# A change to a kernel

A Trainium2 kernel in raw Bass. Each change is traced through the code before it is run; then its result is given, and at the end why.

## The inputs

From the reference program:

~~~python
kernel_name = 'mk_lm_tower_d1_tok_ids256_r4_24edc1'
~~~

The reference program's inputs, by name, type and shape:

~~~text
x: int32 [64, 128]
fside_BS_t: float32 [64, 128]
L0_tok_weight: float32 [64, 256]
L0_attn_Wq: float32 [64, 512]
L0_attn_Wk: float32 [64, 512]
L0_attn_Wv: float32 [64, 512]
L0_attn_Wo: float32 [512, 64]
L0_ffn_router_w1: float32 [64, 32]
L0_ffn_router_b1: float32 [32]
L0_ffn_router_w2: float32 [32, 6]
L0_ffn_router_b2: float32 [6]
L0_ffn_expert_w1: float32 [6, 64, 64]
L0_ffn_expert_b1: float32 [6, 64]
L0_ffn_expert_w2: float32 [6, 64, 64]
L0_ffn_expert_b2: float32 [6, 64]
L0_ffn_expert_w3: float32 [6, 64, 64]
L0_ffn_expert_b3: float32 [6, 64]
~~~

## The kernel

This version passes the check below. Parts that the changes do not touch are left out, as marked.

~~~python
from contextlib import ExitStack
import concourse.bass as bass
from concourse import mybir
F32 = mybir.dt.float32
F32R = mybir.dt.float32r
BF16 = mybir.dt.bfloat16
I32 = mybir.dt.int32
ALU = mybir.AluOpType
ACT = mybir.ActivationFunctionType
AX = mybir.AxisListType
P = 128
D = 64
HEADS = 8
NV = 256
VK = NV // P
NB = 64
S = 128
E = 6
PAIRS = E // 2
EPS = 1e-5
SCALE = float(D) ** 0.5
CG = 8
NG = NV // CG
FB = 16
NF = D // FB
UG = 8
UNITS = NF * NG // UG
UPF = NG // UG
GS_RING, G2_RING, BD_RING = 3, 4, 3
UH = UG // 2
NC = 16
BH = NB // 2
HEAD_ORDER = (0, 2, 4, 6, 1, 3, 5, 7)
T_BANKS = (2, 3, 4, 0)
BANK_ORDER = (0, 2, 1, 3)
QT = 4
TB = 8
STEPS = NB // TB
TOK = TB * S
HT = TOK // 2
RT = 15
LAG = 2
RING = 4
H_RING = 5
C_ID, C_IOTA, C_MASK, C_SEL, C_BM, C_TIE, C_CA, C_CB, C_END = (
    0, 128, 130, 138, 138 + 192, 334, 370, 370 + NC, 370 + 2 * NC)
A_BITS, B_BITS = 0x33, 0xCC
def home(r, m):
    return 4 * (m // 2) + 2 * r + m % 2
def build(nc, x_flat, x_t, consts, tab, wk, wqt, wvt, wo, rw1, rb1, rw2, rb2,
          w1, b1, w2, b2, w3, b3, out):
    vo_dram = nc.dram_tensor("vo_scratch", (NV, HEADS, D), F32, kind="Internal").ap()
    gate_dram = nc.dram_tensor("gate_scratch", (RING, E, TOK), F32, kind="Internal").ap()
    ids_dram = nc.dram_tensor("ids_scratch", (1, NB * S), BF16, kind="Internal").ap()
    with ExitStack() as ctx:
        def sem(name):
            return ctx.enter_context(nc.semaphore(name))
        def sb(name, shape, dt=F32, where=ctx):
            return where.enter_context(nc.sbuf_tensor(name, shape, dt))
        PS = ctx.enter_context(nc.psum_tensor("PS", [P, 8, 512], F32))
        cst = sb("cst", [P, C_END])
        ident = cst[:, C_ID:C_ID + P]
        table = sb("table", [P, VK, D])
        xt_i = sb("xt_i", [P, NB], I32)
# ... lines 65 to 70 left out
        W1s = sb("W1s", [P, E * D])
        b1_s, nb2_s = sb("b1_s", [P, 2, PAIRS]), sb("nb2_s", [P, PAIRS])
        W2s = sb("W2s", [P, PAIRS, 2, D])
        W3s = sb("W3s", [P, PAIRS, D])
        BB = sb("BB", [D, 2, D], F32R)
        mhalf = sb("mhalf", [P, TB])
        xb = [sb(f"xb{i}", [P, TOK], BF16) for i in range(2)]
        att = ExitStack()
        A = sb("A", [P, NG // 2, NV], F32, att)
        VOr = sb("VOr", [P, NG // 2, D], F32, att)
        BD = [sb(f"BD{i}", [P, UH, QT, FB], F32, att) for i in range(BD_RING)]
        ids_i, ids_b = sb("ids_i", [NB, S], I32, att), sb("ids_b", [NB, S], BF16, att)
        b2_s = sb("b2_s", [P, PAIRS], F32, att)
        b3_s = sb("b3_s", [D, D], F32, att)
        b3f = sb("b3f", [D, D], F32, att)
        b3hi, b3lo = sb("b3hi", [D, D], F32R, att), sb("b3lo", [D, D], F32, att)
        b3t = sb("b3t", [D, 2, D], F32, att)
        selb2 = sb("selb2", [P, PAIRS, D], F32, att)
        lnt = sb("lnt", [P, 6, VK], F32, att)
        nT = sb("nT", [P, NV], F32, att)
# ... lines 91 to 103 left out
        WVO = sb("WVO", [P, HEADS, D], F32, setup)
        VOs = sb("VOs", [P, VK, HEADS * D], F32, setup)
        kT = sb("kT", [P, 4, NV], F32, setup)
        TS = sb("TS", [P, NG, CG, HEADS], F32, setup)
# ... lines 108 to 113 left out
        OH = [sb(f"OH{i}", [P, VK, TOK], BF16) for i in range(2)]
# ... lines 115 to 119 left out
        st = sb("st", [P, 4, TB])
        X2 = [sb(f"X2{i}", [P, HT]) for i in range(RING)]
        RH = sb("RH", [P, TOK // 4])
        lg = sb("lg", [P, TB, E])
        lead, beats = sb("lead", [P, TB, E, E]), sb("beats", [P, TB, E, E])
        rank = sb("rank", [P, TB, E])
        ex, second, g1, both = (sb(n, [P, TB, E]) for n in ("ex", "second", "g1", "both"))
        gate = sb("gate", [P, TB, E])
        rt = sb("rt", [P, 8, TB])
        GT = [sb(f"GT{i}", [TB * E, P]) for i in range(2)]
        WB = [sb(f"WB{i}", [P, PAIRS, TOK]) for i in range(RING)]
        GG = [sb(f"GG{i}", [D, HT]) for i in range(RING)]
        GP = sb("GP", [D, HT], F32R)
        H1 = [sb(f"H1{q}", [P, TOK]) for q in range(PAIRS)]
        H2g = [sb(f"H2g{q}", [P, TOK]) for q in range(PAIRS)]
        OT = sb("OT", [P, HT])
        Y = [sb(f"Y{i}", [P, TB, D]) for i in range(2)]
# ... lines 137 to 151 left out
        x_ld = [sem(f"x_ld{i}") for i in range(2)]
        oh_b, h_ps, h_sb = sem("oh_b"), sem("h_ps"), sem("h_sb")
        rem_ok, mid_ok, lo_ok, cut_dve, cut_pool = (sem(n) for n in ("rem_ok", "mid_ok", "lo_ok", "cut_dve", "cut_pool"))
        ln_dve, ln_act, ln_pool = sem("ln_dve"), sem("ln_act"), sem("ln_pool")
        x_ps, x_sb, rh_ps, rh_sb = (sem(n) for n in ("x_ps", "x_sb", "rh_ps", "rh_sb"))
        rl_ps, rt_dve, ex_act, gate_ready, gt_ps, gt_sb = (sem(n) for n in (
            "rl_ps", "rt_dve", "ex_act", "gate_ready", "gt_ps", "gt_sb"))
        gate_st = [sem(f"gate_st{i}") for i in range(2)]
        wb_ld = [[sem(f"wb_ld{i}{q}") for q in range(PAIRS)] for i in range(RING)]
        gg_ld = [sem(f"gg_ld{i}") for i in range(RING)]
        gg_zero, gp_hi, gp_ready = sem("gg_zero"), sem("gp_hi"), sem("gp_ready")
        l1_ps, h1_sb, l2_ps, h2_sb, l3_ps, ot_sb, y_ps, y_sb = (sem(n) for n in (
            "l1_ps", "h1_sb", "l2_ps", "h2_sb", "l3_ps", "ot_sb", "y_ps", "y_sb"))
        y_st = [sem(f"y_st{i}") for i in range(2)]
        B_G, B_LG, B_O, B_OT = 0, 4, 4, 6
        B_H, B_X, B_L1, B_L2, B_Y = 0, 1, 3, 5, 7
        def x_load(eng, i):
            eng.dma_start(xb[i % 2][:], ids_dram[:, i * TOK:(i + 1) * TOK].broadcast_to([P, TOK]))\
               .then_inc(x_ld[i % 2], 16)
        def send_unit(eng, n):
            half = n // 2
            if half == 2 and n % 2 == 0:
                eng.wait_ge(cnt_ld, 32)
            if half >= G2_RING and n % 2 == 0:
                eng.wait_ge(o_ps, 4 * ((half - G2_RING) // 2 + 1))
            for m in BANK_ORDER:
                eng.wait_ge(gs_dve if m >= 2 else gs_act, 2 * n + m % 2 + 1)
                first = home(n % 2, m)
                eng.dma_start(G2[half % G2_RING][first::8, :, :],
                              Gs[n % GS_RING][:, m, :]).then_inc(sent[n % GS_RING][m], 16)
        def bank_sent(eng, n, m):
            eng.wait_ge(sent[n % GS_RING][m], 16 * (n // GS_RING + 1))
        def part_of(tab, i):
            return tab[:, :, i * TB:(i + 1) * TB, :].rearrange("p k b f -> p k (b f)")
        def upper(ap):
            return ap.bitcast(BF16).rearrange("p k b (f two) -> p k b f two", two=2)[:, :, :, :, 1]
        def last_of(ap, i):
            return ap[:, :, i * TB:(i + 1) * TB, (NF - 1) * FB:]
        def two_banks(b):
            return PS[:, b:b + 2, :].rearrange("p b n -> p (b n)")
        def l2_bank(q):
            return B_X if q == 2 else B_L2
        def contraction_after(n):
            fg, r = divmod(n, UPF)
            if fg == 0 or r < 2:
                return ()
            m = 4 * (fg - 1) + 2 * (r - 2)
            return (m, m + 1)
        def o_bank(m):
            return B_O + m % 2 if m < 4 * NF - 2 else B_G + m % 2
        def over(ap, n):
            return ap.unsqueeze(2).broadcast_to([ap.shape[0], ap.shape[1], n])
        def head_pair(ap, b):
            h = HEAD_ORDER[2 * b]
            return ap[:, :, :, h:h + 3:2].rearrange("p g c h -> p h g c")
        block = ctx.enter_context(nc.Block())
        @block.sync
        def _(sp):
# ... lines 210 to 239 left out
            x_load(sp, 3)
            for i in range(STEPS + LAG):
                if i < STEPS:
                    if i + 4 < STEPS:
                        sp.wait_ge(oh_b, VK * (i + 3))
                        x_load(sp, i + 4)
                    sp.wait_ge(gt_sb, i + 1)
                    if i >= RING:
                        for q in range(PAIRS):
                            sp.wait_ge(wb_ld[i % RING][q], 32 * (i // RING))
                        sp.wait_ge(gg_ld[i % RING], 128 * (i // RING))
                    sp.dma_start(gate_dram[i % RING].rearrange("e (t k) -> t e k", k=S),
                                 GT[i % 2][:]).then_inc(gate_st[i % 2], 16)
                    sp.wait_ge(gate_st[i % 2], 16 * (i // 2 + 1))
                    if i >= RING:
                        sp.wait_ge(h2_sb, PAIRS * (i - RING + 1))
                        sp.wait_ge(gp_ready, i - RING + 1)
                    for q in range(PAIRS):
                        for e in range(2):
                            src = gate_dram[i % RING][2 * q + e:2 * q + e + 1].broadcast_to([D, TOK])
# ... lines 260 to 262 left out
                    for w in range(2):
                        for u in range(2):
                            for z in range(2):
                                sp.dma_start(
                                    GG[i % RING][32 * w + 12 * u + 6 * z:32 * w + 12 * u + 6 * z + 6, :],
                                    gate_dram[i % RING][:, u * HT:(u + 1) * HT],
                                ).then_inc(gg_ld[i % RING], 16)
                if i >= LAG:
                    s = i - LAG
                    sp.wait_ge(y_sb, s + 1)
                    sp.dma_start(out[s * TB:(s + 1) * TB].rearrange("t p f -> p t f"),
                                 Y[s % 2][:]).then_inc(y_st[s % 2], 16)
            for i in range(2):
                sp.wait_ge(y_st[i], 16 * (STEPS // 2))
        @block.gpsimd
        def _(pool):
            pool.memset(mhalf[:], -0.5).then_inc(const_ready, 1)
            for u in range(2):
                pool.dma_start(W2s[u * D:(u + 1) * D].rearrange("h q e f -> h (q e) f"),
                               w2.rearrange("e h f -> h e f")).then_inc(ld_w2, 16)
            pool.wait_ge(ln0, 4)
            pool.tensor_scalar(lnt[:, 2, :], lnt[:, 1, :], 1.0 / D, EPS, ALU.mult, ALU.add).then_inc(ln0_pool, 1)
            pool.wait_ge(ln0_pool, 1)
            pool.wait_ge(const_ready, 1)
            pool.tensor_tensor(lnt[:, 3, :], lnt[:, 2, :], mhalf[:, 0:VK], ALU.pow).then_inc(ln0_pool, 1)
            for n in range(UNITS):
                send_unit(pool, n)
            pool.wait_ge(o_ps, NF * 4)
            pool.wait_ge(h_tab, NF * 4 * VK)
            for i in range(RING):
                pool.memset(GG[i][:], 0.0).then_inc(gg_zero, 1)
            def cut(i):
                pool.tensor_tensor(rem_s[1][:], last_of(Htab[:], i), last_of(upper(Htab[:]), i), ALU.subtract)\
                    .then_inc(cut_pool, 1)
                pool.wait_ge(cut_pool, 3 * i - 2)
                pool.tensor_copy(last_of(Hmid[:], i), rem_s[1][:]).then_inc(cut_pool, 1)
                pool.wait_ge(cut_pool, 3 * i - 1)
                pool.tensor_tensor(last_of(Hlo[:], i), rem_s[1][:], last_of(Hmid[:], i), ALU.subtract)\
                    .then_inc(cut_pool, 1)
            def normalise(i):
                pool.wait_ge(ln_dve, 4 * i + 3)
                pool.wait_ge(cut_pool, 3 * min(i + 1, STEPS - 1))
                if i - 2 >= LAG:
                    pool.wait_ge(gp_ready, i - 1 - LAG)
                pool.tensor_scalar(st[:, 2, :], st[:, 1, :], EPS, None, ALU.add).then_inc(ln_pool, 1)
                pool.wait_ge(ln_pool, 2 * i + 1)
                pool.tensor_tensor(st[:, 3, :], st[:, 2, :], mhalf[:], ALU.pow).then_inc(ln_pool, 1)
            pool.wait_ge(gg_zero, RING)
            cut(1)
            normalise(0)
            pool.wait_ge(ln_pool, 2)
            cut(2)
            for i in range(STEPS + LAG):
                s = i - LAG
                if i + 1 < STEPS:
                    normalise(i + 1)
                if s >= 0:
                    pool.wait_ge(gp_hi, s + 1)
                    if i + 1 < STEPS:
                        pool.wait_ge(ln_pool, 2 * (i + 2))
                    elif s >= 1:
                        pool.wait_ge(gp_ready, s)
                    pool.tensor_tensor(GP[32:D], GG[s % RING][32:D], GP[32:D].bitcast(F32), ALU.subtract)\
                        .then_inc(gp_ready, 1)
                if i + 3 < STEPS:
                    if s >= 0:
                        pool.wait_ge(gp_ready, s + 1)
                    else:
                        pool.wait_ge(ln_pool, 2 * (i + 2))
                    cut(i + 3)
        @block.scalar
        def _(act):
# ... lines 335 to 342 left out
            act.wait_ge(nT_ps, 1)
            act.activation(nT[:], PS[:, 6, 0:NV], ACT.Copy).then_inc(nT_sb, 1)
            act.wait_ge(wvo_ps, 1)
            for odd in range(2):
                act.activation(WVO[:, odd::2, :], PS[:, 5 + 2 * odd, 0:4 * D].rearrange("p (h o) -> p h o", o=D),
                               ACT.Copy).then_inc(wvo_sb, 1)
            for k in range(VK):
                act.wait_ge(vo_ps, k + 1)
                act.activation(VOs[:, k, :], PS[:, 6 + k, :], ACT.Copy).then_inc(vo_sb, 1)
            for b, n in ((0, 1), (1, 3)):
                act.wait_ge(t_ps, n)
                act.activation(head_pair(TS[:], b),
                               PS[:, T_BANKS[b], :].rearrange("p (h g c) -> p h g c", h=2, c=CG), ACT.Copy)\
                   .then_inc(t_act, 1)
            for r in range(UPF):
# ... lines 358 to 360 left out
            def o_evac(m):
                act.wait_ge(o_ps, m + 1)
                if m >= 2:
                    act.wait_ge(ot_ps, m - 1)
                act.activation(O1[m % 2][:], PS[:, o_bank(m), :], ACT.Relu).then_inc(o_sb, 1)
            def middle(q, k):
                act.wait_ge(rem_ok, VK * q + k + 1)
                act.activation(Hmid[:, k, :, q * FB:(q + 1) * FB], rem[:, k], ACT.Copy).then_inc(mid_ok, 1)
            for n in range(UNITS):
                for j in (0, 1):
                    if n >= GS_RING:
                        bank_sent(act, n - GS_RING, j)
                    act.wait_ge(g_ps, QT * n + BANK_ORDER.index(j) + 1)
                    act.activation(Gs[n % GS_RING][:, j, :], PS[:, B_G + j, :], ACT.Copy).then_inc(gs_act, 1)
                if n % UPF in (1, 2) and n > 2 * UPF:
                    middle(n // UPF - 2, n % UPF - 1)
                for m in contraction_after(n):
                    o_evac(m)
            for k in range(VK):
                middle(NF - 2, k)
            for m in range(4 * (NF - 1), 4 * NF):
                o_evac(m)
            def relu1(s, q):
                act.wait_ge(l1_ps, PAIRS * s + q + 1)
                if s >= 1:
                    act.wait_ge(l2_ps, PAIRS * (s - 1) + q + 1)
                for u in range(2):
                    ins = act.activation(H1[q][:, u * HT:(u + 1) * HT], PS[:, B_L1 + u, :], ACT.Relu,
                                         bias=b1_s[:, u, q:q + 1])
                ins.then_inc(h1_sb, 1)
            def take_h(i):
                act.wait_ge(h_ps, i + 1)
                if i >= H_RING:
                    act.wait_ge(y_sb, i - H_RING + 1)
                act.activation(H2[i % H_RING][:].rearrange("p t f -> p (t f)"), PS[:, B_H, :], ACT.Copy)\
                   .then_inc(h_sb, 1)
            def gates_hi(s):
                act.wait_ge(gg_ld[s % RING], 128 * (s // RING + 1))
                if s >= 1:
                    act.wait_ge(l3_ps, s)
                act.activation(GP[:], GG[s % RING][:], ACT.Copy).then_inc(gp_hi, 1)
            def squares(i):
                act.wait_ge(ln_dve, 4 * i + 2)
                act.activation(sq[:], xc[:], ACT.Square, scale=1.0 / SCALE).then_inc(ln_act, 1)
            def rows_out(i):
                act.wait_ge(x_ps, i + 1)
                if i >= RING:
                    act.wait_ge(l1_ps, PAIRS * (i - RING + 1))
                act.activation(X2[i % RING][:], PS[:, B_X, :], ACT.Copy).then_inc(x_sb, 1)
            act.wait_ge(ld_b, 48)
            act.wait_ge(ld_r, 64)
            take_h(0)
            squares(0)
            take_h(1)
            rows_out(0)
            for i in range(STEPS + LAG):
                a, b, s, ahead = i < STEPS, i >= LAG, i - LAG, i + 1 < STEPS
                if ahead:
                    squares(i + 1)
                if a:
                    act.wait_ge(rh_ps, i + 1)
                    if i >= 1:
                        act.wait_ge(rl_ps, i)
                    act.activation(RH[:], PS[:, B_X + 1, 0:TOK // 4], ACT.Relu, bias=rb1_s[:, 0:1]).then_inc(rh_sb, 1)
                if b:
                    relu1(s, 1)
                    gates_hi(s)
                if a:
                    act.wait_ge(rt_dve, RT * i + 4)
                    act.activation(ex[:], ex[:], ACT.Exp).then_inc(ex_act, 1)
                if b:
                    relu1(s, 2)
                if a:
                    act.wait_ge(rt_dve, RT * i + 11)
                    act.activation(rt[:, 5, :], rt[:, 4, :], ACT.Exp).then_inc(ex_act, 1)
                if 0 <= s + 1 < STEPS:
                    relu1(s + 1, 0)
                if i + 2 < STEPS:
                    take_h(i + 2)
                if ahead:
                    rows_out(i + 1)
                if b:
                    act.wait_ge(l3_ps, s + 1)
                    act.activation(OT[:], PS[:, B_Y, :], ACT.Copy).then_inc(ot_sb, 1)
                if a:
                    act.wait_ge(gt_ps, i + 1)
                    if i >= 2:
                        act.wait_ge(gate_st[i % 2], 16 * (i // 2))
                    act.activation(GT[i % 2][:], PS[0:TB * E, B_L2, 0:P], ACT.Copy).then_inc(gt_sb, 1)
        @block.tensor
        def _(pe):
            pe.wait_ge(ld_c, 16)
            pe.wait_ge(ln0, 6)
            for k in range(VK):
                ins = pe.transpose(PS[:, 6, k * P:(k + 1) * P], nn0[:, k].rearrange("p u d -> p (u d)"), ident)
            ins.then_inc(nT_ps, 1)
            pe.wait_ge(ld_v, 16)
            pe.wait_ge(ld_o, 16)
            for h in range(HEADS):
                rows = slice(D * (h % 2), D * (h % 2) + D)
                for u in range(2):
                    ins = pe.matmul(PS[u * D:(u + 1) * D, 5 + 2 * (h % 2), h // 2 * D:(h // 2 + 1) * D],
                                    wvt_s[rows, h // 2, :], wo_s[rows, h, :], start=True, stop=True,
                                    skip_group_check=True)
            ins.then_inc(wvo_ps, 1)
            pe.wait_ge(nT_sb, 1)
            pe.wait_ge(wvo_sb, 2)
            for k in range(VK):
                rows = slice(D * k, D * k + D)
                pe.matmul(PS[:, 6 + k, :], nT[rows, k * P:(k + 1) * P], WVO[rows].rearrange("d h o -> d (h o)"),
                          start=True, stop=True).then_inc(vo_ps, 1)
            pe.wait_ge(ld_k, 32)
            for q in range(4):
                rows = slice(D * (q % 2), D * (q % 2) + D)
                ins = pe.matmul(PS[:, q % 2, (q // 2) * NV:(q // 2 + 1) * NV], wk_s[rows, q, :], nT[rows, :],
                                start=True, stop=True)
                if q >= 2:
                    ins.then_inc(k_ps, 1)
            pe.wait_ge(ld_q, 16)
            pe.wait_ge(k_sb, 2)
            for h in range(HEADS):
                rows = slice(D * (h % 2), D * (h % 2) + D)
                x = HEAD_ORDER.index(h)
                ins = pe.matmul(PS[:, T_BANKS[x // 2], (x % 2) * NV:(x % 2 + 1) * NV], wqt_s[rows, h // 2, :],
                                kT[rows, h // 2, :], start=True, stop=True)
                if h % 4 >= 2:
                    ins.then_inc(t_ps, 1)
            pe.wait_ge(t_act, 2)
            pe.wait_ge(t_dve, 2)
            for r in range(UPF):
                if r == 1:
                    pe.wait_ge(vo_sb, 2)
                if r >= 2:
                    pe.wait_ge(a_ready, r - 1)
# ... lines 495 to 502 left out
            def counts():
                pe.wait_ge(oh_ready, 2)
                pe.wait_ge(a_ready, 3)
                for b in range(BH):
                    for u in range(2):
                        ins = pe.matmul(PS[32 * u:32 * u + NC, 5, b * NC:(b + 1) * NC], OHa[:, u * BH + b, :],
                                        OHb[:, u * BH + b, :], start=True, stop=True)
                ins.then_inc(cnt_ps, 1)
            def bias():
                pe.wait_ge(sel_dve, 1)
                pe.wait_ge(ld_w3, 16)
                pe.wait_ge(a_ready, 4)
                for q in range(PAIRS):
                    ins = pe.matmul(PS[0:D, 6, 0:D], selb2[:, q, :], W3s[:, q, :], start=(q == 0), stop=(q == 2))
                ins.then_inc(bias_ps, 1)
            def unit(n):
# ... lines 519 to 522 left out
                for w in range(2):
                    for x in range(UH):
                        for i in BANK_ORDER:
                            if n >= 1 and w == 0 and x == 0:
                                pe.wait_ge(gs_dve if i >= 2 else gs_act, 2 * (n - 1) + i % 2 + 1)
                            rows = slice(32 * i, 32 * i + 32)
                            ins = pe.matmul(PS[32 * x:32 * x + 32, B_G + i, w * NV:(w + 1) * NV],
                                            BD[n % BD_RING][rows, x].rearrange("p c f -> p (c f)")[:, w::2],
                                            A[rows, r * UH + x, :], start=True, stop=True, skip_group_check=True)
                            if w == 1 and x == UH - 1:
                                ins.then_inc(g_ps, 1)
            def contract(m, halves):
# ... lines 535 to 538 left out
                for k in halves:
# ... lines 540 to 543 left out
                    if k == 0:
                        if m >= 4 * NF - 2:
                            pe.wait_ge(gs_act, 2 * UNITS)
                        elif m >= 2:
                            pe.wait_ge(o_sb, m - 1)
                    for u in range(2):
                        f = (FB // 2) * u + 2 * j
                        ins = pe.matmul(PS[u * NB:(u + 1) * NB, o_bank(m), :], cnt[:, k, :],
                                        G2[(2 * fg + k) % G2_RING][:, f:f + 2, :].rearrange("p f a -> p (f a)"),
                                        start=(k == 0), stop=(k == 1), skip_group_check=True)
                    if k == 1:
                        ins.then_inc(o_ps, 1)
            def turn(m):
                pe.wait_ge(o_sb, m + 1)
                if m >= 2:
                    pe.wait_ge(h_tab, VK * (m - 1))
                for x in range(4):
                    ins = pe.transpose(PS[:, B_OT + m % 2, x * P:(x + 1) * P], O1[m % 2][:, x * P:(x + 1) * P], ident)
                ins.then_inc(ot_ps, 1)
            for n in range(UNITS):
                unit(n)
                if n == 0:
                    counts()
                    bias()
                if n % UPF == 0 and n >= 2 * UPF:
                    turn(n - UPF - 1)
                for m in contraction_after(n):
                    contract(m, range(VK))
                    if m % 4:
                        turn(m - 1)
            turn(4 * (NF - 1) - 1)
            for m in range(4 * (NF - 1), 4 * NF):
                contract(m, (0,))
            for m in range(4 * (NF - 1), 4 * NF):
                contract(m, (1,))
                if m % 4:
                    turn(m - 1)
            turn(4 * NF - 1)
            def gather(i):
                pe.wait_ge(oh_b, VK * (i + 1))
                if i == 0:
                    pe.wait_ge(lo_ok, VK * (NF - 1))
                    pe.wait_ge(h_tab, NF * 4 * VK)
                    pe.wait_ge(cut_dve, 3)
                else:
                    pe.wait_ge(cut_pool, 3 * i)
                if i >= 1:
                    pe.wait_ge(h_sb, i)
                high = upper(Htab[:])[:, :, i * TB:(i + 1) * TB].rearrange("p k b f -> p k (b f)")
                parts = (high, part_of(Hmid, i), part_of(Hlo, i))
                for t in range(TB):
                    for k in range(VK):
                        for x, part in enumerate(parts):
                            ins = pe.matmul(PS[:, B_H, t * D:(t + 1) * D], OH[i % 2][:, k, t * S:(t + 1) * S],
                                            part[:, k, t * D:(t + 1) * D], start=(k == 0 and x == 0),
                                            stop=(k == 1 and x == 2))
                ins.then_inc(h_ps, 1)
            def turn_rows(i):
                pe.wait_ge(ln_dve, 4 * i + 4)
                if i > LAG:
                    pe.wait_ge(h2_sb, PAIRS * (i - LAG))
                for j in range(TB // 2):
                    ins = pe.transpose(PS[:, B_X, j * P:(j + 1) * P], nrm[:, j].rearrange("p u d -> p (u d)"), ident)
                ins.then_inc(x_ps, 1)
            def hidden(i):
                pe.wait_ge(x_sb, i + 1)
                if i == 0:
                    pe.wait_ge(ld_r, 64)
                if i >= 1:
                    pe.wait_ge(rh_sb, i)
                for j in range(4):
                    rows = slice(j // 2 * D, j // 2 * D + D)
                    ins = pe.matmul(PS[32 * j:32 * j + 32, B_X + 1, 0:TOK // 4], R1[rows, :],
                                    X2[i % RING][rows, j % 2 * (HT // 2):(j % 2 + 1) * (HT // 2)],
                                    start=True, stop=True, skip_group_check=True)
                ins.then_inc(rh_ps, 1)
            def router(i):
                pe.wait_ge(rh_sb, i + 1)
                if i > LAG:
                    pe.wait_ge(y_sb, i - LAG)
                elif i >= 1:
                    pe.wait_ge(rt_dve, RT * (i - 1) + 1)
                for c in range(2):
                    ins = pe.matmul(PS[:, B_Y, c * 4 * E:(c + 1) * 4 * E], RH[:, c * P:(c + 1) * P], R2[:],
                                    start=True, stop=True)
                ins.then_inc(rl_ps, 1)
            def turn_gates(i):
                pe.wait_ge(gate_ready, i + 1)
                if i >= 1:
                    pe.wait_ge(gt_sb, i)
                if i >= LAG:
                    pe.wait_ge(h2_sb, PAIRS * (i - LAG + 1))
                pe.transpose(PS[0:TB * E, B_L2, 0:P], gate[:].rearrange("p t e -> p (t e)"), ident)\
                  .then_inc(gt_ps, 1)
            def layer1(s, q):
                if PAIRS * s + q >= 1:
                    pe.wait_ge(h1_sb, PAIRS * s + q)
                if s == 0 and q == 0:
                    pe.wait_ge(ld_w1, 16)
                for u in range(2):
                    rows = slice(u * D, (u + 1) * D)
                    ins = pe.matmul(PS[:, B_L1 + u, :], W1s[rows, q * P:(q + 1) * P], X2[s % RING][rows, :],
                                    start=True, stop=True)
                ins.then_inc(l1_ps, 1)
            def layer2(s, q):
                pe.wait_ge(h1_sb, PAIRS * s + q + 1)
                if s == 0 and q == 0:
                    pe.wait_ge(ld_w2, 32)
                if q == 0:
                    pe.wait_ge(gt_sb, min(s + LAG, STEPS))
                if q == 2:
                    pe.wait_ge(rh_sb, min(s + LAG + 1, STEPS))
                elif PAIRS * s + q >= 1:
                    pe.wait_ge(h2_sb, PAIRS * s + q)
                for u, e in ((0, 0), (0, 1), (1, 1), (1, 0)):
                    rows = slice((u ^ e) * D, (u ^ e) * D + D)
                    ins = pe.matmul(PS[e * D:(e + 1) * D, l2_bank(q) + u, :], W2s[rows, q, e, :],
                                    H1[q][rows, u * HT:(u + 1) * HT], start=True, stop=True, skip_group_check=True)
                ins.then_inc(l2_ps, 1)
            def layer3(s, q):
                pe.wait_ge(h2_sb, PAIRS * s + q + 1)
                if q == 0:
                    if s >= 1:
                        pe.wait_ge(y_sb, s)
                    if s + LAG < STEPS:
                        pe.wait_ge(rt_dve, RT * (s + LAG) + 1)
                for u in range(2):
                    ins = pe.matmul(PS[u * D:(u + 1) * D, B_Y, :], W3s[:, q, :], H2g[q][:, u * HT:(u + 1) * HT],
                                    start=(q == 0), stop=False, skip_group_check=True)
                if q == PAIRS - 1:
                    pe.wait_ge(gp_ready, s + 1)
                    ins = pe.matmul(PS[:, B_Y, :], BB[:].rearrange("p u o -> p (u o)"), GP[:], start=False, stop=True,
                                    skip_group_check=True)
                    ins.then_inc(l3_ps, 1)
            def turn_out(s):
                pe.wait_ge(ot_sb, s + 1)
                for j in range(4):
                    ins = pe.transpose(PS[:, B_Y, j * P:(j + 1) * P], OT[:, j * P:(j + 1) * P], ident)
                ins.then_inc(y_ps, 1)
            gather(0)
            gather(1)
            turn_rows(0)
            hidden(0)
            for i in range(STEPS + LAG):
                a, b, s, ahead = i < STEPS, i >= LAG, i - LAG, i + 1 < STEPS
                if b:
                    layer1(s, 1)
                    layer2(s, 0)
                if a:
                    router(i)
                if i + 2 < STEPS:
                    gather(i + 2)
                if b:
                    layer1(s, 2)
                    layer2(s, 1)
                    layer3(s, 0)
                    layer2(s, 2)
                if 0 <= s + 1 < STEPS:
                    layer1(s + 1, 0)
                if b:
                    layer3(s, 1)
                if ahead:
                    turn_rows(i + 1)
                if b:
                    layer3(s, 2)
                if a:
                    turn_gates(i)
                if ahead:
                    hidden(i + 1)
                if b:
                    turn_out(s)
        @block.vector
        def _(dve):
            dve.wait_ge(ld_tab, 16)
            dve.tensor_reduce(lnt[:, 0, :], table[:], AX.X, ALU.add).then_inc(ln0, 1)
            dve.wait_ge(ln0, 1)
            dve.scalar_tensor_tensor(out=xc0[:], in0=lnt[:, 0, :].unsqueeze(2).broadcast_to([P, VK, D]),
                                     scalar=-1.0 / D, in1=table[:], op0=ALU.mult, op1=ALU.add).then_inc(ln0, 1)
            dve.wait_ge(ln0, 2)
            dve.tensor_tensor(sq0[:], xc0[:], xc0[:], ALU.mult).then_inc(ln0, 1)
            dve.wait_ge(ln0, 3)
            dve.tensor_reduce(lnt[:, 1, :], sq0[:], AX.X, ALU.add).then_inc(ln0, 1)
            dve.wait_ge(ld_c, 16)
            dve.wait_ge(ld_x, 16)
            dve.tensor_scalar(xa[:], xt_i[:], A_BITS, None, ALU.bitwise_and).then_inc(x_bits, 1)
            dve.tensor_scalar(xc_[:], xt_i[:], B_BITS, None, ALU.bitwise_and).then_inc(x_bits, 1)
            for n, (oh, bits, at) in enumerate(((OHa, xa, C_CA), (OHb, xc_, C_CB))):
                dve.wait_ge(x_bits, n + 1)
                dve.tensor_tensor(oh[:], bits[:].unsqueeze(2).broadcast_to([P, NB, NC]),
                                  cst[:, at:at + NC].unsqueeze(1).broadcast_to([P, NB, NC]), ALU.is_equal)\
                   .then_inc(oh_ready, 1)
            dve.wait_ge(ld_ids, 16)
            dve.tensor_copy(ids_b[:], ids_i[:]).then_inc(ids_ok, 1)
            dve.wait_ge(ln0_pool, 2)
            for u in range(2):
                dve.tensor_tensor(nn0[:, :, u, :], xc0[:], lnt[:, 3, :].unsqueeze(2).broadcast_to([P, VK, D]),
                                  ALU.mult).then_inc(ln0, 1)
            dve.wait_ge(ld_b, 48)
            for q in range(PAIRS):
                ins = dve.tensor_scalar(selb2[:, q, :], cst[:, C_SEL + q * D:C_SEL + (q + 1) * D], b2_s[:, q:q + 1],
                                        None, ALU.mult)
            ins.then_inc(sel_dve, 1)
            dve.tensor_scalar(nb2_s[:], b2_s[:], -1.0, None, ALU.mult).then_inc(sel_dve, 1)
            for b in range(2):
                dve.wait_ge(k_ps, b + 1)
                dve.tensor_copy(kT[:, b::2, :], PS[:, b, :].rearrange("p (q c) -> p q c", c=NV)).then_inc(k_sb, 1)
            for b, n in ((2, 2), (3, 4)):
                dve.wait_ge(t_ps, n)
                dve.tensor_copy(head_pair(TS[:], b),
                                PS[:, T_BANKS[b], :].rearrange("p (h g c) -> p h g c", h=2, c=CG)).then_inc(t_dve, 1)
            def bd(n):
                fg, r = divmod(n, UPF)
                if fg == 0 and r % 2 == 0:
                    dve.wait_ge(vo_ld[r // 2], 32)
                if n >= BD_RING:
                    dve.wait_ge(g_ps, QT * (n - BD_RING + 1))
                vo = VOr[:, r * UH:(r + 1) * UH, fg * FB:(fg + 1) * FB]
                dve.tensor_tensor(BD[n % BD_RING][:], vo.unsqueeze(2).broadcast_to([P, UH, QT, FB]),
                                  cst[:, C_MASK:C_MASK + QT].unsqueeze(1).unsqueeze(3).broadcast_to([P, UH, QT, FB]),
                                  ALU.mult).then_inc(bd_ready, 1)
            def counts_out():
                dve.wait_ge(cnt_ps, 1)
                for u in range(2):
                    dve.tensor_copy(cnt_l[32 * u:32 * u + NC],
                                    PS[32 * u:32 * u + NC, 5, :].rearrange("a (b n) -> a n b", n=NC)).then_inc(cnt_sb, 1)
            def table_rows(m):
                fg, j = divmod(m, 4)
                dve.wait_ge(ot_ps, m + 1)
                for k in range(VK):
                    o = Htab[:, k].rearrange("p b (f2 u f) -> p f2 u f b", u=2, f=FB // 2)[:, fg, :, 2 * j:2 * j + 2, :]
                    e = table[:, k].rearrange("p (f2 u f) -> p f2 u f", u=2, f=FB // 2)[:, fg, :, 2 * j:2 * j + 2]
                    src = PS[:, B_OT + m % 2, :].rearrange("p (f k u b) -> p k u f b", k=VK, u=2, b=NB)[:, k]
                    dve.tensor_tensor(o, src, e.unsqueeze(3).broadcast_to([P, 2, 2, NB]), ALU.add).then_inc(h_tab, 1)
# ... lines 777 to 794 left out
            def remainder(q, k):
                f = slice(q * FB, (q + 1) * FB)
                dve.wait_ge(h_tab, VK * 4 * (q + 1))
                if q >= 1:
                    dve.wait_ge(lo_ok, VK * (q - 1) + k + 1)
                dve.tensor_tensor(rem[:, k], Htab[:, k, :, f], upper(Htab[:])[:, k, :, f], ALU.subtract)\
                   .then_inc(rem_ok, 1)
            def low(q, k):
                f = slice(q * FB, (q + 1) * FB)
                dve.wait_ge(mid_ok, VK * q + k + 1)
                dve.tensor_tensor(Hlo[:, k, :, f], rem[:, k], Hmid[:, k, :, f], ALU.subtract).then_inc(lo_ok, 1)
            bd(0)
            bd(1)
            for n in range(UNITS):
# ... lines 809 to 817 left out
                mixture_weights(n)
                if n % UPF == 0 and n >= 2 * UPF:
                    table_rows(n - UPF - 1)
                if n >= 2 * UPF:
# ... lines 822 to 828 left out
            def one_hot_ids(i):
                dve.wait_ge(x_ld[i % 2], 16 * (i // 2 + 1))
                if i >= 2:
                    dve.wait_ge(h_ps, i - 1)
                for k in range(VK):
                    dve.tensor_scalar(OH[i % 2][:, k, :], xb[i % 2][:], cst[:, C_IOTA + k:C_IOTA + k + 1], None,
                                      ALU.is_equal).then_inc(oh_b, 1)
# ... lines 836 to 844 left out
            def cut():
                dve.wait_ge(h_tab, NF * 4 * VK)
                dve.tensor_tensor(rem_s[0][:], last_of(Htab[:], 0), last_of(upper(Htab[:]), 0), ALU.subtract)\
                   .then_inc(cut_dve, 1)
                dve.wait_ge(cut_dve, 1)
                dve.tensor_copy(last_of(Hmid[:], 0), rem_s[0][:]).then_inc(cut_dve, 1)
                dve.wait_ge(cut_dve, 2)
                dve.tensor_tensor(last_of(Hlo[:], 0), rem_s[0][:], last_of(Hmid[:], 0), ALU.subtract)\
                   .then_inc(cut_dve, 1)
            def centre(i):
                dve.wait_ge(h_sb, i + 1)
                dve.tensor_reduce(st[:, 0, :], H2[i % H_RING][:], AX.X, ALU.add).then_inc(ln_dve, 1)
                dve.wait_ge(ln_dve, 4 * i + 1)
                dve.scalar_tensor_tensor(out=xc[:], in0=over(st[:, 0, :], D), scalar=-1.0 / D,
                                         in1=H2[i % H_RING][:], op0=ALU.mult, op1=ALU.add).then_inc(ln_dve, 1)
            def variance(i):
                dve.wait_ge(ln_act, i + 1)
                dve.tensor_reduce(st[:, 1, :], sq[:], AX.X, ALU.add).then_inc(ln_dve, 1)
            def normalise(i):
                dve.wait_ge(ln_pool, 2 * i + 2)
                if i >= 1:
                    dve.wait_ge(x_ps, i)
                dve.tensor_tensor(nrm[:].rearrange("p j u d -> p u j d"), xc[:].rearrange("p (u j) d -> p u j d", u=2),
                                  over(st[:, 3, :], D).rearrange("p (u j) d -> p u j d", u=2), ALU.mult)\
                   .then_inc(ln_dve, 1)
            def gate2(s, q):
                dve.wait_ge(l2_ps, PAIRS * s + q + 1)
                dve.wait_ge(wb_ld[s % RING][q], 32 * (s // RING + 1))
                if s >= 1 and q == 0:
                    dve.wait_ge(l3_ps, s)
                dve.scalar_tensor_tensor(out=H2g[q][:], in0=two_banks(l2_bank(q)), scalar=nb2_s[:, q:q + 1],
                                         in1=WB[s % RING][:, q, :], op0=ALU.max, op1=ALU.mult).then_inc(h2_sb, 1)
            def count_it(ins):
                ins.then_inc(rt_dve, 1)
            def then(ins, n):
                ins.then_inc(rt_dve, 1)
                dve.wait_ge(rt_dve, n)
            def rank_experts(i):
                n = RT * i
                dve.wait_ge(rl_ps, i + 1)
                then(dve.tensor_tensor(lg[:].rearrange("p (j c) e -> p j c e", c=2),
                                       PS[:, B_Y, 0:TB * E].rearrange("p (c j e) -> p j c e", c=2, e=E),
                                       rb2_s[:].unsqueeze(1).unsqueeze(1).broadcast_to([P, TB // 2, 2, E]),
                                       ALU.add), n + 1)
                count_it(dve.tensor_reduce(rt[:, 0, :], lg[:], AX.X, ALU.max))
                then(dve.tensor_tensor(lead[:], lg[:].unsqueeze(2).broadcast_to([P, TB, E, E]),
                                       lg[:].unsqueeze(3).broadcast_to([P, TB, E, E]), ALU.subtract), n + 3)
                count_it(dve.tensor_tensor(ex[:], lg[:], over(rt[:, 0, :], E), ALU.subtract))
                then(dve.tensor_tensor(beats[:], lead[:],
                                       cst[:, C_TIE:C_TIE + E * E].rearrange("p (e f) -> p e f", f=E).unsqueeze(1)
                                       .broadcast_to([P, TB, E, E]), ALU.is_ge), n + 5)
                count_it(dve.tensor_reduce(rank[:], beats[:], AX.X, ALU.add))
            def two_best(i):
                n = RT * i
                dve.wait_ge(ex_act, 2 * i + 1)
                dve.wait_ge(rt_dve, n + 6)
                count_it(dve.scalar_tensor_tensor(out=second[:], in0=rank[:], scalar=1.0, in1=ex[:],
                                                  op0=ALU.is_equal, op1=ALU.mult))
                then(dve.tensor_reduce(rt[:, 1, :], ex[:], AX.X, ALU.add), n + 8)
                count_it(dve.tensor_reduce(rt[:, 3, :], second[:], AX.X, ALU.add))
                then(dve.reciprocal(rt[:, 2, :], rt[:, 1, :]), n + 10)
                count_it(dve.scalar_tensor_tensor(out=rt[:, 4, :], in0=rt[:, 3, :], scalar=-1.0, in1=rt[:, 2, :],
                                                  op0=ALU.add, op1=ALU.mult))
            def gates(i):
                n = RT * i
                dve.wait_ge(ex_act, 2 * i + 2)
                count_it(dve.scalar_tensor_tensor(out=g1[:], in0=rank[:], scalar=1.0, in1=over(rt[:, 5, :], E),
                                                  op0=ALU.is_equal, op1=ALU.mult))
                then(dve.tensor_scalar(rt[:, 6, :], rt[:, 5, :], 1.0, None, ALU.add), n + 13)
                count_it(dve.reciprocal(rt[:, 7, :], rt[:, 6, :]))
                then(dve.scalar_tensor_tensor(out=both[:], in0=rank[:], scalar=0.0, in1=g1[:],
                                              op0=ALU.is_equal, op1=ALU.add), n + 15)
                if i >= 1:
                    dve.wait_ge(gt_ps, i)
                dve.tensor_tensor(gate[:], both[:], over(rt[:, 7, :], E), ALU.mult).then_inc(gate_ready, 1)
            def result(s):
                dve.wait_ge(y_ps, s + 1)
                if s >= 2:
                    dve.wait_ge(y_st[s % 2], 16 * (s // 2))
                dve.tensor_tensor(Y[s % 2][:].rearrange("p (u j) o -> p u j o", u=2),
                                  PS[:, B_Y, :].rearrange("p (j u o) -> p u j o", u=2, o=D),
                                  H2[s % H_RING][:].rearrange("p (u j) o -> p u j o", u=2), ALU.add).then_inc(y_sb, 1)
            cut()
            dve.wait_ge(sel_dve, 2)
            centre(0)
            variance(0)
            normalise(0)
            one_hot_ids(2)
            centre(1)
            for i in range(STEPS + LAG):
                a, b, s, ahead = i < STEPS, i >= LAG, i - LAG, i + 1 < STEPS
                if ahead:
                    variance(i + 1)
                if b:
                    gate2(s, 0)
                    if ahead:
                        normalise(i + 1)
                if a:
                    rank_experts(i)
                if b:
                    gate2(s, 1)
                if a:
                    two_best(i)
                if b:
                    gate2(s, 2)
                else:
                    normalise(i + 1)
                if a:
                    gates(i)
                if i + 2 < STEPS:
                    centre(i + 2)
                if i + 3 < STEPS:
                    one_hot_ids(i + 3)
                if b:
                    result(s)
_NAMES = ("x_flat", "x_t", "consts", "tab", "wk", "wqt", "wvt", "wo", "rw1", "rb1", "rw2", "rb2",
          "w1", "b1", "w2", "b2", "w3", "b3")
def shape_constants():
    import numpy as np
    c = np.zeros((P, C_END), np.float32)
    p = np.arange(P)
    c[:, C_ID:C_ID + P] = np.eye(P)
    for k in range(VK):
        c[:, C_IOTA + k] = p + k * P
    c[p, C_MASK + (p // HEADS) % QT] = 1
    for w in range(2):
        for u in range(2):
            for z in range(2):
                for e in range(E):
                    row = 32 * w + 12 * u + 6 * z + e
                    c[(e % 2) * D:(e % 2 + 1) * D, C_SEL + (e // 2) * D + row] = 1
                    c[row, C_BM + 2 * z + u] = 1
    for e in range(E):
        for f in range(E):
            c[:, C_TIE + e * E + f] = 0.0 if f < e else 1.2e-38 if f > e else 3e38
    for k in range(VK):
        for r in range(2):
            for m in range(QT):
                for i in range(4 * QT):
                    at, token = home(r, m) + 8 * i, k * P + (r * UG + 2 * (i // QT) + m // 2) * CG + m % 2 * QT + i % QT
                    c[:, C_CA + at // 8] = token & A_BITS
                    c[:, C_CB + at % 8 * VK + k] = token & B_BITS
    return c
def kernel(x, fside_BS_t, L0_tok_weight, L0_attn_Wq, L0_attn_Wk, L0_attn_Wv, L0_attn_Wo,
           L0_ffn_router_w1, L0_ffn_router_b1, L0_ffn_router_w2, L0_ffn_router_b2,
           L0_ffn_expert_w1, L0_ffn_expert_b1, L0_ffn_expert_w2, L0_ffn_expert_b2,
           L0_ffn_expert_w3, L0_ffn_expert_b3):
    import numpy as np
    from concourse import bacc
    from concourse.bass_utils import run_bass_kernel_spmd
    x = np.asarray(x)
    head_rows = {n: np.asarray(w).reshape(D, D, HEADS).transpose(2, 1, 0).reshape(HEADS * D, D)
                 for n, w in (("q", L0_attn_Wq), ("v", L0_attn_Wv))}
    wo = np.asarray(L0_attn_Wo).reshape(D, HEADS * D)
    b3_rows = np.zeros((D, D), np.asarray(L0_ffn_expert_b3).dtype)
# ... lines 1000 to 1008 left out
    arrays = {
# ... lines 1010 to 1017 left out
        "rw1": np.tile(np.asarray(L0_ffn_router_w1), (2, 1)),
        "rb1": np.tile(np.asarray(L0_ffn_router_b1), 4).reshape(P, 1),
        "rw2": rw2,
        "rb2": np.asarray(L0_ffn_router_b2).reshape(1, E),
        "w1": np.concatenate([w1, w1[:, swapped]]).reshape(P, E * D),
        "b1": np.stack([b1.reshape(PAIRS, P), b1[swapped].reshape(PAIRS, P)]).transpose(2, 0, 1),
        "w2": np.asarray(L0_ffn_expert_w2),
        "b2": np.asarray(L0_ffn_expert_b2).reshape(PAIRS, P).T,
        "w3": np.asarray(L0_ffn_expert_w3).reshape(E * D, D),
        "b3": b3_rows,
# ... lines 1028 to 1030 left out
    for name in _NAMES:
        arrays[name] = np.ascontiguousarray(arrays[name])
        args.append(nc.dram_tensor(name, arrays[name].shape, mybir.dt.from_np(arrays[name].dtype),
                                   kind="ExternalInput").ap())
    out = nc.dram_tensor("h_out", (NB, S, D), F32, kind="ExternalOutput").ap()
# ... lines 1036 to 1039 left out
~~~

## The check

Each version is built for the chip and then run in the instruction-level simulator with its race detector on. The run must end, and the outputs must be finite and agree with the reference within bounds. A version can fail by a data race, a semaphore race, a deadlock, NaN or inf, wrong values, a read of memory that it has not written, or a refusal by the build. The simulator fills memory that was never written with NaN and refuses most reads of bytes that still belong to an earlier tile. The race detector takes semaphore waits and drains, with what follows from them, as order. Queue order serves between TensorE's matmuls and transposes, except in the row-tile case below; on another engine it does not order a compute instruction's write after an earlier compute instruction's read, whatever the distance. It also counts as data races, when nothing orders them, two engines on one PSUM bank and 32-partition quadrant, reads included; two matmuls from different row tiles of one tiling mode into one bank and quadrant; and two Pool instructions in which different Q7 cores both read or both write the same 16 partitions, the cores being counted from each operand's start partition. A wait on an engine's compute instruction covers its earlier compute instructions. Most reads of SBUF or PSUM bytes last written under another tensor's name are refused, padding included.

## Change 1, to the kernel above

~~~diff
--- before.py
+++ after.py
@@ -422,8 +422,9 @@
                     if i >= 1:
                         act.wait_ge(rl_ps, i)
                     act.activation(RH[:], PS[:, B_X + 1, 0:TOK // 4], ACT.Relu, bias=rb1_s[:, 0:1]).then_inc(rh_sb, 1)
+                if s > 0:
+                    relu1(s, 1)
                 if b:
-                    relu1(s, 1)
                     gates_hi(s)
                 if a:
                     act.wait_ge(rt_dve, RT * i + 4)
@@ -433,7 +434,9 @@
                 if a:
                     act.wait_ge(rt_dve, RT * i + 11)
                     act.activation(rt[:, 5, :], rt[:, 4, :], ACT.Exp).then_inc(ex_act, 1)
-                if 0 <= s + 1 < STEPS:
+                if s == -1:
+                    relu1(0, 1)
+                elif 0 <= s + 1 < STEPS:
                     relu1(s + 1, 0)
                 if i + 2 < STEPS:
                     take_h(i + 2)
@@ -446,7 +449,9 @@
                     act.wait_ge(gt_ps, i + 1)
                     if i >= 2:
                         act.wait_ge(gate_st[i % 2], 16 * (i // 2))
-                    act.activation(GT[i % 2][:], PS[0:TB * E, B_L2, 0:P], ACT.Copy).then_inc(gt_sb, 1)
+                    act.activation(GT[i % 2][:], PS[0:TB * E, B_X + 1, HT // 2:HT // 2 + P], ACT.Copy).then_inc(gt_sb, 1)
+                if i == 0:
+                    relu1(0, 0)
         @block.tensor
         def _(pe):
             pe.wait_ge(ld_c, 16)
@@ -633,7 +638,7 @@
                     pe.wait_ge(gt_sb, i)
                 if i >= LAG:
                     pe.wait_ge(h2_sb, PAIRS * (i - LAG + 1))
-                pe.transpose(PS[0:TB * E, B_L2, 0:P], gate[:].rearrange("p t e -> p (t e)"), ident)\
+                pe.transpose(PS[0:TB * E, B_X + 1, HT // 2:HT // 2 + P], gate[:].rearrange("p t e -> p (t e)"), ident)\
                   .then_inc(gt_ps, 1)
             def layer1(s, q):
                 if PAIRS * s + q >= 1:
@@ -649,10 +654,9 @@
                 pe.wait_ge(h1_sb, PAIRS * s + q + 1)
                 if s == 0 and q == 0:
                     pe.wait_ge(ld_w2, 32)
-                if q == 0:
-                    pe.wait_ge(gt_sb, min(s + LAG, STEPS))
                 if q == 2:
                     pe.wait_ge(rh_sb, min(s + LAG + 1, STEPS))
+                    pe.wait_ge(gt_sb, min(s + LAG, STEPS))
                 elif PAIRS * s + q >= 1:
                     pe.wait_ge(h2_sb, PAIRS * s + q)
                 for u, e in ((0, 0), (0, 1), (1, 1), (1, 0)):
@@ -686,11 +690,14 @@
             hidden(0)
             for i in range(STEPS + LAG):
                 a, b, s, ahead = i < STEPS, i >= LAG, i - LAG, i + 1 < STEPS
-                if b:
+                if s > 0:
                     layer1(s, 1)
                     layer2(s, 0)
                 if a:
                     router(i)
+                if s == -1:
+                    layer1(0, 1)
+                    layer2(0, 0)
                 if i + 2 < STEPS:
                     gather(i + 2)
                 if b:
@@ -698,7 +705,7 @@
                     layer2(s, 1)
                     layer3(s, 0)
                     layer2(s, 2)
-                if 0 <= s + 1 < STEPS:
+                if 0 < s + 1 < STEPS:
                     layer1(s + 1, 0)
                 if b:
                     layer3(s, 1)
@@ -710,6 +717,8 @@
                     turn_gates(i)
                 if ahead:
                     hidden(i + 1)
+                if i == 0:
+                    layer1(0, 0)
                 if b:
                     turn_out(s)
         @block.vector
@@ -935,10 +944,10 @@
                 a, b, s, ahead = i < STEPS, i >= LAG, i - LAG, i + 1 < STEPS
                 if ahead:
                     variance(i + 1)
-                if b:
+                if s > 0:
                     gate2(s, 0)
-                    if ahead:
-                        normalise(i + 1)
+                if b and ahead:
+                    normalise(i + 1)
                 if a:
                     rank_experts(i)
                 if b:
@@ -951,6 +960,8 @@
                     normalise(i + 1)
                 if a:
                     gates(i)
+                if s == -1:
+                    gate2(0, 0)
                 if i + 2 < STEPS:
                     centre(i + 2)
                 if i + 3 < STEPS:
~~~

### Trace

1. The diff, hunk by hunk (LAG=2, STEPS=8, so s=i-2; B_X=1, B_L1=3, B_L2=5, B_Y=7, HT=512).
- ACT: `relu1(s,1)` only for s>0; `relu1(0,1)` moves to i=1, `relu1(0,0)` to the end of i=0 (H1, banks 3-4, l1_ps, h1_sb).
- ACT and PE: the gate transpose moves from bank 5, columns 0:128, to bank 2, columns 256:384 (gt_ps, gt_sb).
- PE `layer2`: the `gt_sb` wait moves from q==0 to q==2.
- PE loop: `layer1(0,0)` at the end of i=0; `layer1(0,1)` and `layer2(0,0)` at i=1 after `router(1)`.
- DVE: `gate2(0,0)` at i=1 after `gates(1)`; `normalise` keeps its conditions.

2. Counts. The layer1, relu1, layer2 and gate2 sequences stay (0,0),(0,1),(0,2),(1,0),... on each engine. At i=2, s+1=1 still gives `layer1(1,0)` and `relu1(1,0)`. Every semaphore value keeps its meaning. The new operand lies in PSUM partitions 0:48, columns 256:384, inside one bank, and is legal for PE and ACT.

3. Can the early trips deadlock?
- i=0, PE: router(0), gather(2), turn_rows(1), turn_gates(0), hidden(1), layer1(0,0) (waits ld_w1). ACT ends with rows_out(1), the GT copy (gt_ps 1), relu1(0,0) (l1_ps 1). All are met. X2[0] is covered by `x_sb` 1 in hidden(0).
- i=1, PE: router(1) needs rh_sb 2 (ACT, early in i=1) and rt_dve 1. layer1(0,1) needs h1_sb 1, given at i=0. layer2(0,0) needs h1_sb 1 and ld_w2. gather(3) needs oh_b 8 (DVE i=0), cut_pool 9 and h_sb 3 (ACT i=0). Pool's cut(3) at i=0 follows ln_pool 4 and depends on nothing moved.
- ACT i=1: relu1(0,1) waits l1_ps 2, issued right after router(1). Met.
- DVE i=1: gate2(0,0) waits l2_ps 1 and wb_ld[0][0] 32. SP at i=0 issues those loads after gt_sb 1 and gate_st; the dma lines are left out, the wait value is unchanged. Met.
- i=2: layer1(0,2) needs h1_sb 2, given at i=1. layer2(0,1) needs h1_sb 2 and h2_sb 1, both given at i=1. layer2(0,2) needs h1_sb 3, rh_sb 3 and gt_sb 2, the last from ACT at i=1. No cycle forms.

4. Bank 2 now has these users: hidden writes 0:256 in all four quadrants; ACT reads them into RH; layer2(s,2) writes banks 1 and 2; gate2(s,2) reads them on DVE; turn_gates writes quadrants 0-1; ACT reads them into GT. Pairs with the moved transpose and its copy follow.

5. turn_gates(i) against earlier readers. ACT's RH read of step i: router(i) waited `rh_sb, i + 1` earlier on PE. DVE's gate2(s,2): `pe.wait_ge(h2_sb, PAIRS * (i - LAG + 1))`, at i=2 value 3, which is gate2(0,2). The previous GT copy: `pe.wait_ge(gt_sb, i)`. All three close.

6. layer2(s,2) against the GT copy. In iteration i up to 8 the last transpose was turn_gates(i-1), whose copy gives gt_sb=i=s+2; at i=9 it is still turn_gates(7), with gt_sb=8. The moved wait is `min(s + LAG, STEPS)`: 2 at s=0, 8 at s=6 and s=7. It matches.

7. hidden(i+1) against the GT copy of step i. PE order in the loop is `turn_gates(i)` and then directly `hidden(i + 1)`. hidden waits only `x_sb, i + 2` and `rh_sb, i + 1`. ACT order in iteration i is rows_out(i+1) (x_sb), then the OT copy when b holds, then the GT copy after `gt_ps, i + 1`. So x_sb=i+2 comes from an instruction before the GT copy and does not cover it. In the other direction, the GT copy waits gt_ps i+1 and gate_st, not rh_ps i+2. At i=0: PE transposes into bank 2 and increments gt_ps to 1. ACT then reads PS[0:48, 2, 256:384]. PE, with x_sb 2 and rh_sb 1 met, writes PS[0:32, 2, 0:256] and PS[32:64, 2, 0:256] for j=0,1. Could gate_st order them? It applies only from i>=2 and concerns an earlier DMA. The columns are disjoint, but the bank and quadrants 0-1 are shared. The Trainium skill, "PSUM — Partial Sum Buffer", states that two engines on one bank and quadrant collide even at different addresses. Before the change the copy read bank 5, which hidden never touches. Nothing orders the PE write and the ACT read, from i=0 through i=6.

8. A second point at the same place: the transpose reads 128 rows of `gate`, the hidden matmuls use 64 rows and 32 columns. These are different tiling modes, so the row-tile rule of the check does not apply between them. The ACT RH read of step i+1 follows the GT copy on the same engine, and both are reads.

9. Bank 5 without the `gt_sb` wait at q==0. The gate transpose has left the bank. layer2(s,0) keeps `h2_sb, PAIRS * s`, which covers gate2(s-1,1). For (0,0) the earlier users are o_bank (4, 5) and counts(). The o_evac reads are covered by `turn` waiting o_sb up to 16. The counts read by DVE precedes table_rows on DVE, and gather(0) waits h_tab. This closes.

10. Early layer1(0,0) writes banks 3-4. The last Gs evacuation of bank 3 by DVE precedes the final h_tab increments as far as the printed lines show (mixture_weights is partly left out). Bank 4's o_evac is covered as in step 9. W1s is covered by ld_w1. H1, H2g and WB were allocated after the attention stack. relu1(0,0) writes H1[0] after ACT's chain through h_ps, which follows gather(0) and its waits on h_tab, lo_ok and cut_dve. gate2(0,0) writes H2g[0] after l2_ps 1; nb2_s is covered by `sel_dve, 2`.

11. Neighbours of gate2(0,0) on DVE: gates(1) before it writes `gate`, centre(3) after it uses H2, st and xc. No operand is shared. It reads banks 5-6. ACT has no access to bank 5 any more, and the next PE write, layer2(0,1), waits h2_sb 1. layer3(0,0) waits h2_sb 1 and rt_dve 31 as before.

12. Weighing. The reordering keeps the counts and forms no wait cycle; it needs no new space, so the build should succeed. The one open pair is step 7: ACT's GT copy and PE's hidden(i+1) matmuls on bank 2, quadrants 0-1, with no semaphore either way. It is present on every schedule from i=0. The data columns are disjoint, so NaN or wrong values would not come first in the simulator. The forecast is a data race, a PSUM bank conflict.

Verdict before the run: it fails with a data race (chance of passing: 4 in 100).

### Result

The version failed with a data race.

~~~text
PsumBankConflict: PSUM bank conflict (core 0): PE WRITE(PS) and the earlier Activation READ(PS) both use PSUM bank 2, partitions 0-31, and nothing orders them: the earlier instruction is Activation instruction #84 and engine PE is only synchronized with Activation instructions through #83.
Prior Instruction I-732 : ACT Activation wait:S[gt_ps]>=1 out=[dt.float32@GT0_set:[[128, 48], [1, 128]]] in=[dt.float32@PS_set+1280:[[4096, 48], [1, 128]], 0, 1, 0] func=ActivationFunctionType.Copy  update:S[gt_sb]++1
Current Instruction I-2134 :  PE Matmult wait:S[rh_sb]>=1 out=[dt.float32@PS_set+1024:[[4096, 32], [1, 256]]] in=[dt.float32@X21_set:[[512, 64], [1, 256]], dt.float32@R1_set:[[32, 64], [1, 32]]] start_tensor_calc=True stop_tensor_calc=True tile_size=(64, 32) tile_position=(0, 0) 
~~~

## Trying a fix

Step 7 found it: Activation #84 is the step-0 GT copy (`PS_set+1280`, 48 partitions), while the PE write at `PS_set+1024` is `hidden(1)`, whose `rh_sb` wait of 1 covers only the earlier RH read. Before overwriting bank 2, `hidden(i)` must wait for copy i-1, hence `gt_sb` at i.

~~~diff
--- before.py
+++ after.py
@@ -617,4 +617,5 @@
                 if i >= 1:
                     pe.wait_ge(rh_sb, i)
+                    pe.wait_ge(gt_sb, i)
                 for j in range(4):
                     rows = slice(j // 2 * D, j // 2 * D + D)
~~~

`hidden(i + 1)` now starts after the GT copy of step i, for every i from 0 to 6. That copy needs only `gt_ps`, an older `gate_st`, and ACT work fed by PE instructions already issued before `hidden`, so no wait cycle appears. No count or space changes. The last `layer2` calls keep their own `gt_sb` wait. The remaining risk is a pair hidden behind the first report, chiefly the early bank 3 to 6 accesses whose setup lines are partly left out. Chance of passing: 87 in 100.

The patched version passed the check.

The run confirms the added order in the simulator; the patched version was not run on a chip. It cures the fault and gives up the overlap of `hidden(i + 1)` with the copy. The same wait between the loop's two calls would do too. The forecast's "needs only" is false if read as the waits themselves: before the copy, ACT in loop iteration `i` also waits on DVE (`ln_dve`, `rt_dve` and, in `take_h(i + 2)`, `y_sb` at `i - 2`, met by `result(i - 3)` one iteration earlier) and, in `gates_hi`, on the loads counted by `gg_ld`. None of these waits needs `hidden(i + 1)`, so the conclusion that no wait cycle appears stands.

## Why change 1 failed

The rule is that of the Trainium skill, "PSUM — Partial Sum Buffer", as step 7 cites it. Before the change the copy read bank 5, whose next writer (`turn_gates(1)` after step 0, `layer2(s, 0)` after later steps) waited on `gt_sb`. By that page a chip would be harmed when the two overlap: a collision error and mostly wrong reads, here of the gates (not run on a chip).

The trace in hindsight. Step 7 decided it: it set `hidden(i + 1)`'s waits against ACT's order and named the pair that the message reports.

One statement was false, without effect on the verdict: step 9 gives `o_bank` and `counts()` as the earlier users of bank 5, but the matmuls into `PS[..., 5 + 2 * (h % 2), ...]` and ACT's copy into `WVO` also use it; `pe.wait_ge(wvo_sb, 2)` covers that read. Step 4's list of bank 2's users is likewise complete only for the main loop: the matmuls through `T_BANKS` and those of `unit`, with the copies that read them, use the bank too. They come before `hidden(0)`, whose place and waits the change leaves alone.

Steps 3, 9 and 10 rested partly on left-out lines, among them the `wb_ld` loads, the call of `counts_out`, and `mixture_weights`. The patched version keeps the reordered `layer1`, `relu1`, `layer2` and `gate2` calls and has no `gt_sb` wait at `q == 0` in `layer2`, so its pass settles those doubts for the simulator only. The trace named no second fault.

To carry over. When a PSUM output moves into free columns of a bank already in use, list the bank's accesses by other engines around the new write and the new read, quadrant by quadrant. Check that the new write is ordered after the earlier reads, and that the next PE write is ordered after the new reader's copy, by a semaphore wait of its own or by one that follows from others. Disjoint columns in one bank and quadrant do not separate two engines.
